# A change to a kernel

A Trainium2 kernel in raw Bass. Each change is traced through the code before it is run; then its result is given, and at the end why.

## The inputs

The reference program's inputs, by name, type and shape:

~~~text
x: float32 [8, 256, 256]
cond_1024: float32 [8, 256]
L0_cond_Wx: float32 [256, 1024]
L0_cond_Wh: float32 [256, 1024]
L0_cond_b: float32 [1024]
L1_cond_Wx: float32 [256, 256]
L1_cond_Wh: float32 [256, 256]
L1_cond_b: float32 [256]
L2_cond_gate_w: float32 [768, 4]
L2_cond_gate_b: float32 [4]
L2_cond_time_w: float32 [256, 8]
L2_cond_time_b: float32 [8]
L2_cond_ew1: float32 [4, 256, 1024]
L2_cond_eb1: float32 [4, 1024]
L2_cond_ew2: float32 [4, 1024, 256]
L2_cond_eb2: float32 [4, 256]
L2_cond_sw1: float32 [256, 1024]
L2_cond_sb1: float32 [1024]
L2_cond_sw2: float32 [1024, 256]
L2_cond_sb2: float32 [256]
L3_cond_Wx: float32 [256, 1024]
L3_cond_Wh: float32 [256, 1024]
L3_cond_b: float32 [1024]
~~~

## The kernel

This version passes the check below. Parts that the changes do not touch are left out, as marked.

~~~python
from contextlib import ExitStack
import concourse.bass as bass
from concourse import mybir
F32 = mybir.dt.float32
F16 = mybir.dt.float16
I32 = mybir.dt.int32
ALU = mybir.AluOpType
ACT = mybir.ActivationFunctionType
AX_X = mybir.AxisListType.X
P = 128
HALVES = 2
GATES = 4
PARTS = 2
GATE_COLUMN = (3, 1, 0, 2)
CANDIDATE = 3
BLOCK = 32
PASS = 2 * BLOCK
# ... lines 18 to 20 left out
TANH_SCALE = 0.7978845608028654
CUBIC = 0.044715
H_SCALE = 256.0
W_TOP = 2.0 ** 14
def cond_residual_kernel(nc, x, cond_1024, L0_Wx, L0_Wh, L0_b, L1_Wx, L1_Wh, L1_b, gate_w, gate_b, time_w, time_b,
                         ew1, eb1, ew2, eb2, sw1, sb1, sw2, sb2, L3_Wx, L3_Wh, L3_b, out):
    B, T, D = x.shape
    E, _, H = ew1.shape
    assert D == HALVES * P and B == 8 and T % PASS == 0 and L0_Wh.shape == (D, GATES * D)
    PASSES = T // PASS
    BLOCKS = T // BLOCK
    TOK = BLOCK * B
    COLS = HALVES * B
# ... lines 34 to 42 left out
    XTILES = TOK // P
# ... lines 44 to 73 left out
    with ExitStack() as ctx:
        def sb(name, shape, dt=F32):
            return ctx.enter_context(nc.sbuf_tensor(name, shape, dt))
        def psum(name):
            return ctx.enter_context(nc.psum_tensor(name, [P, 512], F32))
        def sem(name):
            return ctx.enter_context(nc.semaphore(name))
        wx = sb("wx", [P, HALVES, GATES * D])
        wh = sb("wh", [P, HALVES, GATES * D])
        wh16 = sb("wh16", [P, PARTS, HALVES, GATES * D], F16)
        wx1 = sb("wx1", [P, HALVES, D])
        wh1 = sb("wh1", [P, HALVES, D])
        wh1_16 = sb("wh1_16", [P, PARTS, HALVES, D], F16)
# ... lines 87 to 90 left out
        gate_w_sb = sb("gate_w_sb", [P, 3 * HALVES, E])
        time_w_sb = sb("time_w_sb", [P, HALVES, 2 * E])
        gate_b_sb = sb("gate_b_sb", [1, E])
        time_b_sb = sb("time_b_sb", [1, 2 * E])
        ident = sb("ident", [P, P])
        ones = sb("ones", [P, P])
        keep = sb("keep", [P, 2, T])
# ... lines 98 to 101 left out
        up_scale = sb("up_scale", [P, 3])
        up_half = sb("up_half", [P, 3])
        z_scale = sb("z_scale", [P, 3])
        ident_z = sb("ident_z", [P, 2, P])
# ... lines 106 to 112 stand in the diff
        cell = sb("cell", [P, HALVES, 1 + GATES, B])
        prod = sb("prod", [P, HALVES, 2, B])
        o_scaled = sb("o_scaled", [P, HALVES, B])
        tanh_c = sb("tanh_c", [P, HALVES, B])
        rnn_x = sb("rnn_x", [P, 2, BLOCK, HALVES, B])
        rnn_xz = sb("rnn_xz", [P, BLOCK, HALVES, B])
        rnn_h = sb("rnn_h", [P, 2, BLOCK, HALVES, B])
        rnn_h16 = sb("rnn_h16", [P, HALVES, PARTS, B], F16)
        first_rnn = sb("first_rnn", [P, COLS])
        first_h3 = sb("first_h3", [P, GATES * COLS])
        rnn_zt = sb("rnn_zt", [P, HALVES, B])
        rnn_zs = sb("rnn_zs", [P, HALVES, B])
        x1 = sb("x1", [P, T, HALVES, B])
# ... lines 126 to 130 left out
        gate_in = sb("gate_in", [P, 3, HALVES, B])
        gtmp = sb("gtmp", [P, COLS])
        silu = sb("silu", [P, COLS])
        gs = sb("gs", [B, 64])
        spread = sb("spread", [B, E, B])
        wb = sb("wb", [P, E, B])
        whf = wh[:].rearrange("p k n -> p (k n)")
        y_back = [whf[:, e * BANK:(e + 1) * BANK] for e in range(E)] + [wh1[:].rearrange("p k n -> p (k n)")]
        y_back = [a.rearrange("p (t h b) -> p t h b", h=HALVES, b=B) for a in y_back]
        x2 = rnn_x
# ... lines 141 to 153 stand in the diff
        expert_dma = [sem(f"expert_dma{e}") for e in range(NE)]
        consts, pool_c = sem("consts"), sem("pool_consts")
        vec_ps, vec_ready = sem("vec_ps"), sem("vec_ready")
        w_max_ready, w_top_ready, high_ready, wh_split, wh1_split = (
# ... lines 158 to 160 left out
        z_ready, zs_ready, gates_ready, prod_ready, cell_ready, o_ready, cell_tanh, h_parts, h_ready = (
            sem(n) for n in ("z_ready", "zs_ready", "gates_ready", "prod_ready", "cell_ready", "o_ready",
                             "cell_tanh", "h_parts", "h_ready"))
        rnn_x_ready, rnn_xz_ps, rnn_xz_ready = sem("rnn_x_ready"), sem("rnn_xz_ps"), sem("rnn_xz_ready")
        rnn_z_ready, rnn_zt_ready, rnn_zs_ready, rnn_tanh, rnn_h1_ready, rnn_h_ready = (
            sem(n) for n in ("rnn_z_ready", "rnn_zt_ready", "rnn_zs_ready", "rnn_tanh", "rnn_h1_ready", "rnn_h_ready"))
# ... lines 167 to 169 left out
        down_done, y_evac, y_masked, y_shared = sem("down_done"), sem("y_evac"), sem("y_masked"), sem("y_shared")
        g_dve, g_act, g_pe, g_chain, g_shifted = (
            sem(n) for n in ("gate_dve", "gate_act", "gate_pe", "gate_chain", "gate_shifted"))
        wb_ready = sem("wb_ready")
# ... lines 174 to 178 left out
            return vec[:, ROWS[name] + n:ROWS[name] + n + 1]
        def columns(name, n, start=0):
            return vec[:, ROWS[name] + start:ROWS[name] + start + n]
        def bias_over(name, n, start):
# ... lines 183 to 193 stand in the diff
            if isinstance(i, int) and not 0 <= PASS * i + s - BLOCK < T:
                return None
            t = s - BLOCK
            return t % BLOCK, (t // BLOCK) % 2, i * PASS + t, 2 * i + t // BLOCK
        def experts_a(i, s):
            if isinstance(i, int) and i == 0:
                return None
            if isinstance(i, int) and i == PASSES:
                return FAST, s, PASSES - 1
            return SLOW, s, i - 1
        FIRST_H3 = 20
        def experts_b(s):
            c = PASSES + s // SPREAD
            return (MIDDLE, s % SPREAD, c) if c < BLOCKS else None
        LOAD_SLOT = 24
        assert all(SPREAD * (c - PASSES + 1) < BLOCK * (c - 2) + LOAD_SLOT for c in range(PASSES, BLOCKS))
        def combine(ops, on, n, parity, k):
            flat = "p t h b -> p (t h) b"
            acc = x2[:, parity].rearrange(flat)
# ... lines 213 to 217 left out
            if n > 0 or k > 1:
                on.wait_ge(x2_sum, E * n + k - 1)
            ops.tensor_tensor(part[:].rearrange(flat), back, wb[:, k - 1, None, :].to_broadcast([P, 2 * BLOCK, B]),
                              ALU.mult).then_inc(x2_part, 1)
            on.wait_ge(x2_part, E * n + k)
            base = y_back[E].rearrange(flat) if k == 1 else acc
            ops.tensor_tensor(acc, base, part[:].rearrange(flat), ALU.add).then_inc(x2_sum, 1)
        @block.sync
        def _(sp):
            def at(v):
                return v if isinstance(v, int) else sp.snap(v)
# ... lines 229 to 260 left out
            sp.dma_start(gate_w_sb[:], gate_w.rearrange("(k p) n -> p k n", p=P)).then_inc(gate_params_in, 16)
            sp.dma_start(time_w_sb[:], time_w.rearrange("(k p) n -> p k n", p=P)).then_inc(gate_params_in, 16)
            sp.dma_start(gate_b_sb[:], gate_b.rearrange("(a n) -> a n", a=1)).then_inc(gate_params_in, 16)
# ... lines 264 to 292 left out
            def load_block(n):
                if n > 0:
                    sp.wait_ge(x2_sum, E * n)
# ... lines 296 to 309 left out
            for s in range(T):
# ... lines 311 to 315 left out
                if experts_b(s) is not None:
                    store_experts(*experts_b(s))
# ... lines 318 to 322 left out
        def _(pe):
            def mm(out_ap, lhsT, rhs, start, stop):
                return nc.tensor.matmul(out_ap, lhsT, rhs, start=start, stop=stop, skip_group_check=True)
            def tb(ap):
                return ap.rearrange("p (t b) -> p t b", b=B)
            def gate_column(gate, m):
                return GATE_COLUMN[gate] * D + m * P
            def transposes(n):
                pe.wait_ge(x_in, 16 * XTILES * (n + 1))
                for k in range(HALVES):
                    for j in range(XTILES):
                        last = nc.tensor.transpose(bulk[0][:, (XTILES * k + j) * P:(XTILES * k + j + 1) * P],
                                                   x_rows[:, j, k * P:(k + 1) * P], ident[:])
                last.then_inc(xT_ps, 1)
            def x_product(fill, r, rhs):
                j, k = r // HALVES, r % HALVES
                m, gate = fill // 2, 2 * (fill % 2) + j
                c = gate_column(gate, m)
                last = mm(tb(bulk[fill % 2][:, j * TOK:(j + 1) * TOK]), wx[:, k, c:c + P], rhs[:, :, k, :],
# ... lines 342 to 362 stand in the diff
                    last = mm(bank[:, n * B:(n + 1) * B], wh[:, k, c:c + P], cond_T()[:, k], k == 0, k == 1)
                if n == GATES * HALVES - 1:
                    last.then_inc(h0_z, 1)
            def rnn_step(slot, parity, done, c):
                if slot == 0:
                    pe.wait_ge(rnn_x_ready, c + 1)
                    for m in range(HALVES):
                        for k in range(HALVES):
                            last = mm(tb(bulk[1][:, m * TOK:(m + 1) * TOK]), wx1[:, k, m * P:(m + 1) * P],
                                      rnn_x[:, parity, :, k, :], k == 0, k == 1)
                    last.then_inc(rnn_xz_ps, 1)
                pe.wait_ge(rnn_h_ready, done + 1)
                for k in range(HALVES):
                    for m in range(HALVES):
                        for a in range(PARTS):
                            last = mm(z1[:, m * PARTS * B:(m + 1) * PARTS * B], wh1_16[:, a, k, m * P:(m + 1) * P],
                                      rnn_h16[:, k].rearrange("p a b -> p (a b)"), k == m == a == 0, k == a == 1)
                last.then_inc(rnn_z_ready, 1)
            def expert_products(win, w, c):
                for n in win.matmuls(w):
                    kind, q = items[n // MM_PER_ITEM]
                    r = n % MM_PER_ITEM
                    e, g = q // GPE, q % GPE
                    if kind == "up":
                        if r == 0 and q == 0:
                            pe.wait_ge(x1_ready, c + 1)
                        if r == 0 and q >= 2:
                            pe.wait_ge(u_ready, GROUPS * c + q - 1)
                        j, k = r // HALVES, r % HALVES
                        last = mm(tb(up_ps[q % 2][:, j * TOK:(j + 1) * TOK]),
                                  up_w[:, e, k, (GROUP * g + j) * P:(GROUP * g + j + 1) * P],
                                  x1[:, bass.ds(c * BLOCK, BLOCK), k, :], k == 0, k == 1)
                        if r == MM_PER_ITEM - 1:
                            last.then_inc(up_done, 1)
                    else:
                        if r == 0:
                            pe.wait_ge(hid_ready, GROUPS * c + q + 1)
                            if g == 0 and e > 0:
                                pe.wait_ge(y_evac, 2 * (NE * c + e))
                        m, j = r // GROUP, r % GROUP
                        last = mm(down_ps[:, m * TOK:(m + 1) * TOK],
                                  down_w[:, e, GROUP * g + j, m * P:(m + 1) * P],
                                  hid[:, q % 4, j * TOK:(j + 1) * TOK], g == 0 and r == 0,
                                  g == GPE - 1 and j == GROUP - 1)
                        if r == MM_PER_ITEM - 1 and g == GPE - 1:
                            last.then_inc(down_done, 1)
            pe.wait_ge(rows_in, 16 * (6 + 2 * GATES * HALVES))
            pe.wait_ge(consts, 2)
            nc.tensor.transpose(up_ps[0][:, 0:NROWS], rows[0:NROWS, :], ident[0:NROWS, 0:NROWS]).then_inc(vec_ps, 1)
            transposes(0)
# ... lines 413 to 419 stand in the diff
                if fill >= 2:
                    pe.wait_ge(xz_ready, fill - 1)
                for r in range(2 * HALVES):
                    x_product(fill, r, xT[:, 0])
            pe.wait_ge(w1_in, 32)
            for m in range(HALVES):
                for k in range(HALVES):
                    last = mm(z1[:, m * B:(m + 1) * B], wh1[:, k, m * P:(m + 1) * P], cond_T()[:, k], k == 0, k == 1)
            last.then_inc(rnn_z_ready, 1)
            pe.wait_ge(first_rnn_ready, 1)
# ... lines 430 to 436 stand in the diff
                    if r == 0:
                        if fill == 1 and with_rnn is not None:
                            pe.wait_ge(rnn_xz_ready, with_rnn + 1)
# ... lines 440 to 442 left out
            def body_a(i):
                for s in range(PASS if lstm_at(i) else BLOCK):
                    slot, parity = s % BLOCK, s // BLOCK
                    if lstm_at(i):
                        lstm_step(PASS * i + s, 1, slot)
                    if isinstance(i, int) and i == 0 and 0 <= s - FIRST_H3 < GATES * HALVES:
                        if s == FIRST_H3:
                            pe.wait_ge(wh_in, 32)
                        first_h(up_ps[0], s - FIRST_H3)
                    if slot == 0:
                        pe.wait_ge(xz_ready, FILLS * (2 * i + parity + 1))
                    r = rnn_at(i, s)
                    if r is not None:
                        rnn_step(*r)
                    if lstm_at(i):
                        n = 2 * i + parity + 1
                        if slot == 2:
                            transposes(n)
# ... lines 461 to 473 stand in the diff
            pe.wait_ge(h0_added, 2)
            with pe.Fori(1, PASSES) as i:
                body_a(i)
            body_a(PASSES)
            pe.wait_ge(gate_params_in, 64)
# ... lines 479 to 491 stand in the diff
            for fill in range(FILLS):
                if fill >= 2:
                    pe.wait_ge(xz_ready, FILLS * XB + fill - 1)
                for r in range(2 * HALVES):
# ... lines 496 to 502 stand in the diff
                    for k in range(HALVES):
                        half = B // XTILES
                        last = nc.tensor.transpose(
                            bulk[0][:, j * D + k * P:j * D + (k + 1) * P],
                            x3[:, k, half * j:half * (j + 1)].rearrange("p b t -> p (b t)"), ident[:])
                last.then_inc(out_ps, 1)
            for s in range(T):
                n, slot = divmod(s, BLOCK)
                parity, last_block = n % 2, n == BLOCKS - 1
                lstm_step(T + s, 2, slot)
# ... lines 513 to 515 left out
                    out_transposes(n - 1)
                if not last_block:
                    if slot == PRODUCTS_SLOT:
                        pe.wait_ge(x2_sum, E * (n + 2))
# ... lines 520 to 543 stand in the diff
            def expert_steps(win, w, c):
                for q in range(GROUPS):
                    if w == win.tanh[q]:
                        act.wait_ge(poly_done, GROUPS * c + q + 1)
                        nc.scalar.activation(inner[:, q % 2], inner[:, q % 2], ACT.Tanh,
                                             scale=TANH_SCALE).then_inc(th_done, 1)
                for e in range(NE):
                    if w == win.out[e]:
                        act.wait_ge(down_done, NE * c + e + 1)
                        act.wait_ge(expert_dma[e], 32 + 16 * c)
                        for m in range(HALVES):
                            bias = column("eb2", HALVES * e + m) if e < E else column("sb2", m)
                            nc.scalar.activation(y[:, e, :, m, :],
                                                 down_ps[:, m * TOK:(m + 1) * TOK].rearrange("p (t b) -> p t b", b=B),
                                                 ACT.Identity, bias=bias, scale=0.5).then_inc(y_evac, 1)
                for q in range(GROUPS):
                    if w == win.square[q]:
# ... lines 561 to 563 left out
                        nc.scalar.activation(inner[:, q % 2], u[:, q % 4], ACT.Square,
                                             scale=CUBIC ** 0.5).then_inc(sq_ready, 1)
            act.wait_ge(vec_ready, 1)
            nc.scalar.activation(silu[:], columns("cond", COLS), ACT.Sigmoid).then_inc(g_act, 1)
            def body_a(i):
                for s in range(PASS if lstm_at(i) else BLOCK):
                    if lstm_at(i):
                        lstm_gates(PASS * i + s, 0)
                    r = rnn_at(i, s)
                    if r is not None:
                        rnn_step(*r)
                    if lstm_at(i):
                        lstm_cell(PASS * i + s)
                    if experts_a(i, s) is not None:
                        expert_steps(*experts_a(i, s))
# ... lines 579 to 590 left out
        def _(dve):
            chained = [0]
            def then(ins):
                chained[0] += 1
                ins.then_inc(g_chain, 1)
                dve.wait_ge(g_chain, chained[0])
            def find_max(n, w):
                nc.vector.tensor_reduce(w_max[:, n:n + 1], w[:].rearrange("p k n -> p (k n)"), AX_X, ALU.max,
                                        apply_absolute_value=True).then_inc(w_max_ready, 1)
            def find_scale(n):
                one = slice(n, n + 1)
                dve.wait_ge(w_top_ready, n + 1)
                then(nc.vector.tensor_scalar(w_pow[:, one], w_top[:, one], 2.0 ** -100, None, ALU.max))
                then(nc.vector.tensor_scalar(w_pow[:, one].bitcast(I32), w_pow[:, one].bitcast(I32), 0x7F800000, None,
                                             ALU.bitwise_and))
                then(nc.vector.reciprocal(w_inv[:, one], w_pow[:, one]))
                then(nc.vector.tensor_scalar(up_scale[:, one], w_inv[:, one], W_TOP, None, ALU.mult))
                then(nc.vector.tensor_scalar(up_half[:, one], up_scale[:, one], 0.5, None, ALU.mult))
                then(nc.vector.tensor_scalar(z_scale[:, one], up_scale[:, one], H_SCALE, None, ALU.mult))
                nc.vector.tensor_scalar(unscale[:, one], w_pow[:, one], 1.0 / (W_TOP * H_SCALE), None, ALU.mult)
                if n != 1:
                    nc.vector.tensor_scalar(ident_z[:, n // 2], ident[:], z_scale[:, one], None, ALU.mult)
# ... lines 613 to 617 left out
            def split_high(n, w, w16):
                one = slice(n, n + 1)
                for factor, cols in weight_parts(n):
                    last = nc.vector.tensor_scalar(w16[:, 0, :, cols], w[:, :, cols], factor[:, one], None, ALU.mult)
                return last
            def split_low(n, w, w16, done):
                one = slice(n, n + 1)
                for factor, cols in weight_parts(n):
                    last = nc.vector.scalar_tensor_tensor(w16[:, 1, :, cols], w[:, :, cols], factor[:, one],
                                                          w16[:, 0, :, cols], ALU.mult, ALU.subtract)
                last.then_inc(done, 1)
            def split_weights(n, w, w16, done):
                find_scale(n)
                then(split_high(n, w, w16))
# ... lines 632 to 667 stand in the diff
                    for m in range(HALVES):
                        last = nc.vector.tensor_scalar(
                            rnn_xz[:, :, m, :], bulk[1][:, m * TOK:(m + 1) * TOK].rearrange("p (t b) -> p t b", b=B),
                            column("L1_b", m), None, ALU.add)
                    last.then_inc(rnn_xz_ready, 1)
                    dve.wait_ge(rnn_xz_ready, c + 1)
                    if isinstance(c, int) and c == 0:
                        then(nc.vector.tensor_tensor(rnn_xz[:, 0].rearrange("p h b -> p (h b)"),
                                                     rnn_xz[:, 0].rearrange("p h b -> p (h b)"), first_rnn[:],
                                                     ALU.add))
                zp = z1[:, 0:COLS * PARTS].rearrange("p (n a b) -> p n a b", a=PARTS, b=B)
# ... lines 679 to 694 stand in the diff
                    last = nc.vector.tensor_copy(
                        xT[:, parity, :, k, :].rearrange("p t b -> p b t"),
                        bulk[0][:, k * TOK:(k + 1) * TOK].rearrange("p (b t) -> p b t", t=BLOCK))
                last.then_inc(xT_ready, 1)
            def take_xz(n, fill, parity, bias):
                m, gate = fill // 2, 2 * (fill % 2)
                dve.wait_ge(xz_ps, FILLS * n + fill + 1)
# ... lines 702 to 708 stand in the diff
            def next_products(n, slot, parity, bias):
                fill, r = divmod(slot - PRODUCTS_SLOT, 5)
                if 0 <= fill < FILLS and r == 4:
                    take_xz(n, fill, parity, bias)
            def expert_steps(win, w, c):
                for q in range(GROUPS):
                    if w == win.hid[q]:
                        dve.wait_ge(th_done, GROUPS * c + q + 1)
                        nc.vector.scalar_tensor_tensor(hid[:, q % 4], inner[:, q % 2], 1.0, u[:, q % 4],
                                                       ALU.add, ALU.mult).then_inc(hid_ready, 1)
                for q in range(GROUPS):
                    if w == win.up[q]:
                        dve.wait_ge(up_done, GROUPS * c + q + 1)
                        e, g = q // GPE, q % GPE
                        bias = bias_over("eb1", GROUP, e * TILES + g * GROUP) if e < E else \
                            bias_over("sb1", GROUP, g * GROUP)
                        nc.vector.tensor_tensor(u[:, q % 4].rearrange("p (j n) -> p j n", j=GROUP),
                                                up_ps[q % 2][:].rearrange("p (j n) -> p j n", j=GROUP),
                                                bias, ALU.add).then_inc(u_ready, 1)
# ... lines 728 to 734 left out
            split_weights(0, wh, wh16, wh_split)
            dve.wait_ge(vec_ready, 1)
            for fill in range(FILLS):
# ... lines 738 to 744 stand in the diff
            nc.vector.tensor_copy(first_rnn[:], z1[:, 0:COLS]).then_inc(first_rnn_ready, 1)
            nc.vector.memset(rnn_h16[:], 0.0).then_inc(rnn_h_ready, 1)
            def sum_span(n):
                a, b_ = SPANS[n]
                return nc.vector.reduce_sum(sums[:, n].rearrange("p h b -> p (h b)"),
                                            x1[:, a:b_].rearrange("p t h b -> p (h b) t"), AX_X)
            def in_drain(s):
                if s == 1:
                    find_scale(2)
                elif s == 4:
                    split_high(2, wh, wh16).then_inc(high_ready, 1)
                elif s == 7:
                    dve.wait_ge(high_ready, 1)
                    split_low(2, wh, wh16, wh_split)
                elif s in (10, 13):
                    assert SPANS[1][1] <= T - BLOCK
                    dve.wait_ge(x1_ready, BLOCKS - 1)
                    sum_span((s - 10) // 3)
            def body_a(i):
                for s in range(PASS if lstm_at(i) else BLOCK):
                    slot, parity = s % BLOCK, s // BLOCK
# ... lines 766 to 780 stand in the diff
                            nc.vector.tensor_copy(first_h3[:], up_ps[0][:, 0:GATES * COLS]).then_inc(h0_added, 1)
                            dve.wait_ge(wh_in, 32)
                            find_max(2, wh)
                        if slot == 3:
# ... lines 785 to 791 stand in the diff
                                                           ALU.add).then_inc(rnn_x_ready, 1)
                    if r is not None and r[0] == BLOCK - 1:
                        _, rparity, done, c = r
                        dve.wait_ge(rnn_tanh, done + 1)
                        nc.vector.tensor_tensor(x1[:, bass.ds(c * BLOCK, BLOCK)].rearrange("p t h b -> p (t h b)"),
                                                rnn_x[:, rparity].rearrange("p t h b -> p (t h b)"),
                                                rnn_h[:, rparity].rearrange("p t h b -> p (t h b)"),
                                                ALU.add).then_inc(x1_ready, 1)
                    if experts_a(i, s) is not None:
                        expert_steps(*experts_a(i, s))
                    if not lstm_at(i):
# ... lines 803 to 808 left out
            then(sum_span(2))
            head, wrist, proprio = (sums[:, n] for n in range(3))
            lengths = [b_ - a for a, b_ in SPANS]
            then(nc.vector.tensor_tensor(gate_in[:, 1], head, proprio, ALU.add))
            then(nc.vector.tensor_tensor(gate_in[:, 2], wrist, proprio, ALU.add))
            then(nc.vector.tensor_tensor(gate_in[:, 0], gate_in[:, 1], wrist, ALU.add))
            then(nc.vector.tensor_scalar(gate_in[:, 0], gate_in[:, 0], 1.0 / T, None, ALU.mult))
            then(nc.vector.tensor_scalar(gate_in[:, 1], gate_in[:, 1], 1.0 / (lengths[0] + lengths[2]), None, ALU.mult))
            then(nc.vector.tensor_scalar(gate_in[:, 2], gate_in[:, 2], 1.0 / (lengths[1] + lengths[2]), None, ALU.mult))
            dve.wait_ge(g_act, 1)
            then(nc.vector.tensor_tensor(gtmp[:], silu[:], columns("cond", COLS), ALU.mult))
            nc.vector.tensor_copy(silu[:].rearrange("p (h b) -> p h b", h=HALVES),
                                  gtmp[:].rearrange("p (b h) -> p h b", h=HALVES)).then_inc(g_dve, 1)
            dve.wait_ge(g_pe, 1)
            mod, logits, shifted, expd = gs[:, 0:8], gs[:, 16:20], gs[:, 8:12], gs[:, 12:16]
            score, rank, top, wgt = gs[:, 20:24], gs[:, 24:28], gs[:, 28:32], gs[:, 32:36]
# ... lines 825 to 831 stand in the diff
            dve.wait_ge(g_act, 2)
            then(nc.vector.reduce_sum(gs[:, 41:42], expd, AX_X))
            then(nc.vector.reciprocal(gs[:, 42:43], gs[:, 41:42]))
            then(nc.vector.tensor_scalar(score, expd, gs[:, 42:43], None, ALU.mult))
            then(nc.vector.memset(rank, 0.0))
            for j in range(E):
                s_j = score[:, j:j + 1]
                if j > 0:
                    then(nc.vector.scalar_tensor_tensor(rank[:, 0:j], score[:, 0:j], s_j, rank[:, 0:j],
                                                        ALU.is_lt, ALU.add))
                if j < E - 1:
                    then(nc.vector.scalar_tensor_tensor(rank[:, j + 1:E], score[:, j + 1:E], s_j, rank[:, j + 1:E],
                                                        ALU.is_le, ALU.add))
            then(nc.vector.scalar_tensor_tensor(top, rank, 2.0, score, ALU.is_lt, ALU.mult))
            then(nc.vector.reduce_sum(gs[:, 43:44], top, AX_X))
            then(nc.vector.tensor_scalar(gs[:, 44:45], gs[:, 43:44], 1e-8, None, ALU.add))
            then(nc.vector.reciprocal(gs[:, 45:46], gs[:, 44:45]))
            then(nc.vector.tensor_scalar(wgt, top, gs[:, 45:46], None, ALU.mult))
# ... lines 850 to 856 stand in the diff
            XB = BLOCKS + 1
            for fill in range(FILLS):
                take_xz(XB, fill, 0, "L3_b")
            dve.wait_ge(xz_ready, FILLS * (XB + 1))
            dve.wait_ge(h0_added, 2)
            add_first_h(first_h3[:])
            start_lstm()
            def take_out(n):
                dve.wait_ge(out_ps, n + 1)
                if n > 0:
                    dve.wait_ge(stored, 16 * XTILES * n)
                nc.vector.tensor_copy(out_rows[:].rearrange("p j d -> p (j d)"), bulk[0][:]).then_inc(out_ready, 1)
# ... lines 869 to 883 stand in the diff
                            x2[:, parity, :, m, :].rearrange("p t b -> p b t"), ALU.mult, ALU.add)
                    last.then_inc(x3_ready, 1)
                if experts_b(s) is not None:
                    expert_steps(*experts_b(s))
            take_out(BLOCKS - 1)
        @block.gpsimd
        def _(pool):
            nc.gpsimd.memset(ident[:], 0.0).then_inc(pool_c, 1)
            nc.gpsimd.memset(ones[:], 1.0).then_inc(consts, 1)
# ... lines 893 to 906 left out
            def expert_steps(win, w, c):
                for q in range(GROUPS):
                    if w == win.square[q]:
# ... lines 910 to 912 left out
                        nc.gpsimd.tensor_tensor(v, v, u[:, q % 4], ALU.mult).then_inc(pool_chain, 1)
                        pool.wait_ge(pool_chain, n + 1)
                        nc.gpsimd.tensor_tensor(v, v, u[:, q % 4], ALU.add).then_inc(poly_done, 1)
                for e in (1, 2, E):
                    if w == win.out[e]:
                        pool.wait_ge(y_evac, 2 * (NE * c + e + 1))
                        if e < E:
                            mask = keep[:, e - 1, bass.ds(c * BLOCK, BLOCK)]
                            nc.gpsimd.tensor_tensor(
                                y[:, e].rearrange("p t h b -> p t (h b)"), y[:, e].rearrange("p t h b -> p t (h b)"),
                                mask[:, :, None].to_broadcast([P, BLOCK, COLS]), ALU.mult).then_inc(y_masked, 1)
                        else:
                            nc.gpsimd.tensor_tensor(
                                y[:, e].rearrange("p t h b -> p (t h b)"), y[:, e].rearrange("p t h b -> p (t h b)"),
                                x1[:, bass.ds(c * BLOCK, BLOCK)].rearrange("p t h b -> p (t h b)"),
                                ALU.add).then_inc(y_shared, 1)
# ... lines 929 to 937 left out
            pool.wait_ge(wb_ready, 1)
# ... lines 939 to 963 left out
~~~

## The check

Each version is built for the chip and then run in the instruction-level simulator with its race detector on. The run must end, and the outputs must be finite and agree with the reference within bounds. A version can fail by a data race, a semaphore race, a deadlock, NaN or inf, wrong values, a read of memory that it has not written, or a refusal by the build. The simulator fills memory that was never written with NaN and refuses most reads of bytes that still belong to an earlier tile.

## Change 1, to the kernel above

~~~diff
--- before.py
+++ after.py
@@ -106,7 +106,7 @@
         unscale = sb("unscale", [P, 3])
         x_rows = sb("x_rows", [P, XTILES, D])
         xT = sb("xT", [P, 2, BLOCK, HALVES, B])
-        xz = sb("xz", [P, 2, BLOCK, HALVES, GATES, B])
+        xz = sb("xz", [P, 2, HALVES, BLOCK, GATES, B])
         h_seq = sb("h_seq", [P, BLOCK, HALVES, B])
         h16 = sb("h16", [P, HALVES, PARTS, B], F16)
         zs = sb("zs", [P, HALVES, GATES, B])
@@ -141,13 +141,11 @@
         part = sb("part", [P, BLOCK, HALVES, B])
         x3 = sb("x3", [P, HALVES, B, BLOCK])
         out_rows = sb("out_rows", [P, XTILES, D])
-        z_even = psum("z_even")
+        z_banks = [psum("z_half0"), psum("z_half1")]
         z1 = psum("z_rnn")
         up_ps = [psum("up0"), psum("up1")]
         down_ps = psum("down")
         bulk = [psum("bulk0"), psum("bulk1")]
-        spare = psum("spare")
-        z_banks = [z_even, spare]
         y_dram = nc.dram_tensor("expert_out", [BLOCKS, 1 + NE, P, BANK], F32, kind="Internal").ap()
         rows_in, x_in, wx_in, wh_in, w1_in, gate_params_in = (
             sem(n) for n in ("rows_in", "x_in", "wx_in", "wh_in", "w1_in", "gate_params_in"))
@@ -183,11 +181,12 @@
             return columns(name, n, start)[:, :, None].to_broadcast([P, n, TOK])
         def cond_T():
             return columns("cond", COLS).rearrange("p (b h) -> p h b", h=HALVES)
-        assert 4 * GATES * COLS * PARTS == 512 and BLOCK % 8 == 0
-        def z_of(slot):
-            at_ = slot % 4 * GATES * COLS * PARTS
-            return z_banks[slot // 4 % 2][:, at_:at_ + GATES * COLS * PARTS].rearrange("p (n a b) -> p n a b",
-                                                                                      a=PARTS, b=B)
+        LAID = 8
+        Z_COLS = GATES * PARTS * B
+        assert LAID * Z_COLS == 512 and BLOCK % LAID == 0
+        def z_of(slot, m):
+            first = slot % LAID * Z_COLS
+            return z_banks[m][:, first:first + Z_COLS].rearrange("p (g a b) -> p g a b", a=PARTS, b=B)
         def lstm_at(i):
             return not (isinstance(i, int) and i == PASSES)
         def rnn_at(i, s):
@@ -342,21 +341,25 @@
                           k == 0, k == HALVES - 1)
                 if r == 2 * HALVES - 1:
                     last.then_inc(xz_ps, 1)
-            def lay_xz(parity, slot, lstm):
-                out_z = z_banks[slot // 4 % 2][:].rearrange("p (n a b) -> p n a b", a=PARTS, b=B)[:, :, 0]
-                mm(out_z, ident_z[:, lstm], xz[:, parity, slot:slot + 4].rearrange("p t h g b -> p (t h g) b"),
-                   True, False)
+            def lay_xz(parity, slot, lstm, steps):
+                if not (isinstance(steps, int) and steps == 0):
+                    pe.wait_ge(zs_ready, HALVES * steps)
+                for m in range(HALVES):
+                    out_z = z_banks[m][:].rearrange("p (n a b) -> p n a b", a=PARTS, b=B)[:, :, 0]
+                    mm(out_z, ident_z[:, lstm], xz[:, parity, m, slot:slot + LAID].rearrange("p t g b -> p (t g) b"),
+                       True, False)
             def lstm_step(step, starts, slot):
-                zp = z_of(slot).rearrange("p n a b -> p n (a b)")
-                pe.wait_ge(h_ready, step + starts)
                 for k in range(HALVES):
+                    pe.wait_ge(h_ready, HALVES * (step + starts - 1) + k + 1)
                     for m in range(HALVES):
+                        zp = z_of(slot, m).rearrange("p g a b -> p g (a b)")
                         for gate in range(GATES):
-                            n, c = GATES * m + gate, gate_column(gate, m)
+                            c = gate_column(gate, m)
                             for a in range(PARTS):
-                                last = mm(zp[:, n], wh16[:, a, k, c:c + P], h16[:, k].rearrange("p a b -> p (a b)"),
+                                last = mm(zp[:, gate], wh16[:, a, k, c:c + P], h16[:, k].rearrange("p a b -> p (a b)"),
                                           False, k == a == 1)
-                last.then_inc(z_ready, 1)
+                        if k == 1:
+                            last.then_inc(z_ready, 1)
             def first_h(bank, n):
                 c = gate_column(n % GATES, n // GATES)
                 for k in range(HALVES):
@@ -413,7 +416,7 @@
             pe.wait_ge(vec_ready, 1)
             pe.wait_ge(wh_in, 16)
             for n in range(GATES * HALVES):
-                first_h(spare, n)
+                first_h(down_ps, n)
             pe.wait_ge(wx_in, 16)
             pe.wait_ge(xT_ready, 1)
             for fill in range(FILLS):
@@ -430,7 +433,7 @@
             pe.wait_ge(wh1_split, 1)
             pe.wait_ge(wh_split, 1)
             pe.wait_ge(h0_added, 1)
-            lay_xz(0, 0, 0)
+            lay_xz(0, 0, 0, 0)
             def next_products(n, slot, rhs, with_rnn):
                 fill, r = divmod(slot - PRODUCTS_SLOT, 5)
                 if 0 <= fill < FILLS and r < 4:
@@ -461,13 +464,14 @@
                         if slot == PRODUCTS_SLOT:
                             pe.wait_ge(xT_ready, n + 1)
                         next_products(n, slot, xT[:, 1 - parity], None if r is None else r[3])
+                    if experts_a(i, s) is not None:
+                        expert_products(*experts_a(i, s))
+                    if lstm_at(i):
                         if slot == BLOCK - 1:
                             pe.wait_ge(xz_ready, FILLS * (n + 1))
-                            lay_xz(1 - parity, 0, 0)
-                        elif slot % 4 == 3:
-                            lay_xz(parity, slot + 1, 0)
-                    if experts_a(i, s) is not None:
-                        expert_products(*experts_a(i, s))
+                            lay_xz(1 - parity, 0, 0, PASS * i + s + 1)
+                        elif slot % LAID == LAID - 1:
+                            lay_xz(parity, slot + 1, 0, PASS * i + s + 1)
             body_a(0)
             for e in range(NE):
                 pe.wait_ge(expert_dma[e], 32)
@@ -479,13 +483,13 @@
             pe.wait_ge(rnn_xz_ready, BLOCKS)
             pe.wait_ge(g_dve, 1)
             for n in range(3 * HALVES):
-                mm(spare[0:B, 0:E], gate_in[:, n // HALVES, n % HALVES, :], gate_w_sb[:, n, :], n == 0, False)
-            mm(spare[0:B, 0:E], ones[0:1, 0:B], gate_b_sb[0:1, :], False, True)
+                mm(bulk[0][0:B, 0:E], gate_in[:, n // HALVES, n % HALVES, :], gate_w_sb[:, n, :], n == 0, False)
+            mm(bulk[0][0:B, 0:E], ones[0:1, 0:B], gate_b_sb[0:1, :], False, True)
             for n in range(HALVES):
                 mm(bulk[1][0:B, 0:2 * E], silu[:, n * B:(n + 1) * B], time_w_sb[:, n, :], n == 0, False)
             mm(bulk[1][0:B, 0:2 * E], ones[0:1, 0:B], time_b_sb[0:1, :], False, True).then_inc(g_pe, 1)
             pe.wait_ge(g_dve, 2)
-            mm(spare[:, 0:E * B], ones[0:B, :], spread[:].rearrange("p e b -> p (e b)"), True, True).then_inc(g_pe, 1)
+            mm(bulk[0][:, 0:E * B], ones[0:B, :], spread[:].rearrange("p e b -> p (e b)"), True, True).then_inc(g_pe, 1)
             XB = BLOCKS + 1
             pe.wait_ge(wx_in, 32)
             pe.wait_ge(x2_sum, E)
@@ -496,7 +500,7 @@
                     x_product(fill, r, x2[:, 0])
             pe.wait_ge(wh_split, 2)
             pe.wait_ge(h0_added, 3)
-            lay_xz(0, 0, 1)
+            lay_xz(0, 0, 1, T)
             def out_transposes(n):
                 pe.wait_ge(x3_ready, n + 1)
                 for j in range(XTILES):
@@ -520,24 +524,26 @@
                         if n > 0:
                             pe.wait_ge(out_ready, n)
                     next_products(XB + n + 1, slot, x2[:, 1 - parity], None)
-                if slot % 4 == 3 and slot < BLOCK - 1:
-                    lay_xz(parity, slot + 1, 1)
+                if experts_b(s) is not None:
+                    expert_products(*experts_b(s))
+                if slot % LAID == LAID - 1 and slot < BLOCK - 1:
+                    lay_xz(parity, slot + 1, 1, T + s + 1)
                 elif slot == BLOCK - 1 and not last_block:
                     pe.wait_ge(xz_ready, FILLS * (XB + n + 2))
-                    lay_xz(1 - parity, 0, 1)
-                if experts_b(s) is not None:
-                    expert_products(*experts_b(s))
+                    lay_xz(1 - parity, 0, 1, T + s + 1)
             out_transposes(BLOCKS - 1)
         @block.scalar
         def _(act):
             def lstm_gates(step, n):
-                act.wait_ge(zs_ready, step + 1)
-                nc.scalar.activation(cell[:, :, 1:1 + GATES].rearrange("p h g b -> p h (g b)"),
-                                     zs[:].rearrange("p h g b -> p h (g b)"), ACT.Tanh,
-                                     scale=unscale[:, n:n + 1]).then_inc(gates_ready, 1)
+                for m in range(HALVES):
+                    act.wait_ge(zs_ready, HALVES * step + m + 1)
+                    nc.scalar.activation(cell[:, m, 1:1 + GATES].rearrange("p g b -> p (g b)"),
+                                         zs[:, m].rearrange("p g b -> p (g b)"), ACT.Tanh,
+                                         scale=unscale[:, n:n + 1]).then_inc(gates_ready, 1)
             def lstm_cell(step):
-                act.wait_ge(cell_ready, step + 1)
-                nc.scalar.activation(tanh_c[:], cell[:, :, 0], ACT.Tanh, scale=0.5).then_inc(cell_tanh, 1)
+                for m in range(HALVES):
+                    act.wait_ge(cell_ready, HALVES * step + m + 1)
+                    nc.scalar.activation(tanh_c[:, m], cell[:, m, 0], ACT.Tanh, scale=0.5).then_inc(cell_tanh, 1)
             def rnn_step(slot, parity, done, c):
                 act.wait_ge(rnn_zs_ready, done + 1)
                 nc.scalar.activation(rnn_h[:, parity, slot], rnn_zs[:], ACT.Tanh).then_inc(rnn_tanh, 1)
@@ -632,36 +638,58 @@
                 split_low(n, w, w16, done)
             def start_lstm():
                 nc.vector.memset(cell[:, :, 0], 0.0)
-                nc.vector.memset(h16[:], 0.0).then_inc(h_ready, 1)
+                nc.vector.memset(h16[:], 0.0).then_inc(h_ready, HALVES)
             def add_first_h(product):
-                first = xz[:, 0, 0]
+                first = xz[:, 0, :, 0]
                 product = product.rearrange("p (h g b) -> p h g b", h=HALVES, g=GATES)
                 nc.vector.tensor_tensor(first[:, :, 0], first[:, :, 0], product[:, :, 0], ALU.add)
                 nc.vector.scalar_tensor_tensor(
                     first[:, :, 1:GATES].rearrange("p h g b -> p h (g b)"),
                     product[:, :, 1:GATES].rearrange("p h g b -> p h (g b)"), 0.5,
                     first[:, :, 1:GATES].rearrange("p h g b -> p h (g b)"), ALU.mult, ALU.add).then_inc(h0_added, 1)
-            def lstm_z(step, slot):
-                zp = z_of(slot)
-                dve.wait_ge(z_ready, step + 1)
-                nc.vector.reduce_sum(zs[:].rearrange("p h g b -> p (h g) b"), zp.rearrange("p n a b -> p n b a"),
-                                     AX_X).then_inc(zs_ready, 1)
-            def lstm_c(step):
-                dve.wait_ge(gates_ready, step + 1)
-                nc.vector.scalar_tensor_tensor(prod[:], cell[:, :, 2:4], 1.0, cell[:, :, 0:2], ALU.add,
+            def z_sum(step, slot, m):
+                dve.wait_ge(z_ready, HALVES * step + m + 1)
+                nc.vector.reduce_sum(zs[:, m], z_of(slot, m).rearrange("p g a b -> p g b a"), AX_X).then_inc(zs_ready, 1)
+            def gate_products(step, m):
+                dve.wait_ge(gates_ready, HALVES * step + m + 1)
+                nc.vector.scalar_tensor_tensor(prod[:, m], cell[:, m, 2:4], 1.0, cell[:, m, 0:2], ALU.add,
                                                ALU.mult).then_inc(prod_ready, 1)
-                dve.wait_ge(prod_ready, step + 1)
-                nc.vector.scalar_tensor_tensor(cell[:, :, 0], prod[:, :, 0], 0.5, prod[:, :, 1], ALU.mult,
+            def new_cell(step, m):
+                dve.wait_ge(prod_ready, HALVES * step + m + 1)
+                nc.vector.scalar_tensor_tensor(cell[:, m, 0], prod[:, m, 0], 0.5, prod[:, m, 1], ALU.mult,
                                                ALU.add).then_inc(cell_ready, 1)
-                nc.vector.tensor_scalar(o_scaled[:], cell[:, :, GATES], 1.0, H_SCALE / 2, ALU.add,
+            def output_gate(m):
+                nc.vector.tensor_scalar(o_scaled[:, m], cell[:, m, GATES], 1.0, H_SCALE / 2, ALU.add,
                                         ALU.mult).then_inc(o_ready, 1)
-            def lstm_h(step, slot):
-                dve.wait_ge(cell_tanh, step + 1)
-                dve.wait_ge(o_ready, step + 1)
-                nc.vector.tensor_tensor(h_seq[:, slot], o_scaled[:], tanh_c[:], ALU.mult).then_inc(h_parts, 1)
-                nc.vector.tensor_tensor(h16[:, :, 0], o_scaled[:], tanh_c[:], ALU.mult).then_inc(h_parts, 1)
-                dve.wait_ge(h_parts, 2 * (step + 1))
-                nc.vector.tensor_tensor(h16[:, :, 1], h_seq[:, slot], h16[:, :, 0], ALU.subtract).then_inc(h_ready, 1)
+            def h_high(step, slot, m):
+                dve.wait_ge(cell_tanh, HALVES * step + m + 1)
+                dve.wait_ge(o_ready, HALVES * step + m + 1)
+                nc.vector.tensor_tensor(h_seq[:, slot, m], o_scaled[:, m], tanh_c[:, m], ALU.mult).then_inc(h_parts, 1)
+                nc.vector.tensor_tensor(h16[:, m, 0], o_scaled[:, m], tanh_c[:, m], ALU.mult).then_inc(h_parts, 1)
+            def h_low(step, slot, m):
+                dve.wait_ge(h_parts, PARTS * (HALVES * step + m + 1))
+                nc.vector.tensor_tensor(h16[:, m, 1], h_seq[:, slot, m], h16[:, m, 0], ALU.subtract).then_inc(h_ready, 1)
+            def lstm_step(step, slot, rnn):
+                z_sum(step, slot, 0)
+                z_sum(step, slot, 1)
+                if rnn is not None:
+                    rnn_z(*rnn)
+                gate_products(step, 0)
+                if rnn is not None:
+                    rnn_sum(*rnn)
+                new_cell(step, 0)
+                gate_products(step, 1)
+                output_gate(0)
+                new_cell(step, 1)
+                output_gate(1)
+                h_high(step, slot, 0)
+                if rnn is not None:
+                    rnn_high(*rnn)
+                h_low(step, slot, 0)
+                h_high(step, slot, 1)
+                if rnn is not None:
+                    rnn_low(*rnn)
+                h_low(step, slot, 1)
             def rnn_z(slot, parity, done, c):
                 if slot == 0:
                     dve.wait_ge(rnn_xz_ps, c + 1)
@@ -679,16 +707,19 @@
                 dve.wait_ge(rnn_z_ready, done + 2)
                 nc.vector.scalar_tensor_tensor(rnn_zt[:], zp[:, :, 1], unscale[:, 1:2], rnn_xz[:, slot], ALU.mult,
                                                ALU.add).then_inc(rnn_zt_ready, 1)
+            def rnn_sum(slot, parity, done, c):
+                zp = z1[:, 0:COLS * PARTS].rearrange("p (n a b) -> p n a b", a=PARTS, b=B)
                 dve.wait_ge(rnn_zt_ready, done + 1)
                 nc.vector.scalar_tensor_tensor(rnn_zs[:], zp[:, :, 0], unscale[:, 1:2], rnn_zt[:], ALU.mult,
                                                ALU.add).then_inc(rnn_zs_ready, 1)
-            def rnn_split(slot, parity, done, c):
+            def rnn_high(slot, parity, done, c):
                 dve.wait_ge(rnn_tanh, done + 1)
-                h = rnn_h[:, parity, slot]
-                nc.vector.tensor_scalar(rnn_h16[:, :, 0], h, H_SCALE, None, ALU.mult).then_inc(rnn_h1_ready, 1)
+                nc.vector.tensor_scalar(rnn_h16[:, :, 0], rnn_h[:, parity, slot], H_SCALE, None,
+                                        ALU.mult).then_inc(rnn_h1_ready, 1)
+            def rnn_low(slot, parity, done, c):
                 dve.wait_ge(rnn_h1_ready, done + 1)
-                nc.vector.scalar_tensor_tensor(rnn_h16[:, :, 1], h, H_SCALE, rnn_h16[:, :, 0], ALU.mult,
-                                               ALU.subtract).then_inc(rnn_h_ready, 1)
+                nc.vector.scalar_tensor_tensor(rnn_h16[:, :, 1], rnn_h[:, parity, slot], H_SCALE, rnn_h16[:, :, 0],
+                                               ALU.mult, ALU.subtract).then_inc(rnn_h_ready, 1)
             def take_xT(n, parity):
                 dve.wait_ge(xT_ps, n + 1)
                 for k in range(HALVES):
@@ -702,7 +733,7 @@
                 for j in range(2):
                     half = (None, ALU.add) if gate + j == 0 else (0.5, ALU.add, ALU.mult)
                     last = nc.vector.tensor_scalar(
-                        xz[:, parity, :, m, gate + j, :],
+                        xz[:, parity, m, :, gate + j, :],
                         bulk[fill % 2][:, j * TOK:(j + 1) * TOK].rearrange("p (t b) -> p t b", b=B),
                         column(bias, GATES * m + gate + j), *half)
                 last.then_inc(xz_ready, 1)
@@ -738,7 +769,7 @@
                 take_xz(0, fill, 0, "L0_b")
             dve.wait_ge(h0_z, 1)
             dve.wait_ge(xz_ready, FILLS)
-            add_first_h(spare[:, 0:GATES * COLS])
+            add_first_h(down_ps[:, 0:GATES * COLS])
             start_lstm()
             split_weights(1, wh1, wh1_16, wh1_split)
             dve.wait_ge(rnn_z_ready, 1)
@@ -766,15 +797,11 @@
                     step = PASS * i + s
                     r = rnn_at(i, s)
                     if lstm_at(i):
-                        lstm_z(step, slot)
-                    if r is not None:
-                        rnn_z(*r)
+                        lstm_step(step, slot, r)
+                    elif r is not None:
+                        for part_ in (rnn_z, rnn_sum, rnn_high, rnn_low):
+                            part_(*r)
                     if lstm_at(i):
-                        lstm_c(step)
-                    if r is not None:
-                        rnn_split(*r)
-                    if lstm_at(i):
-                        lstm_h(step, slot)
                         n = 2 * i + parity + 1
                         if isinstance(i, int) and i == 0 and s == FIRST_H3 + GATES * HALVES:
                             dve.wait_ge(h0_z, 2)
@@ -785,7 +812,7 @@
                             take_xT(n, 1 - parity)
                         next_products(n, slot, 1 - parity, "L0_b")
                         if slot == BLOCK - 1:
-                            dve.wait_ge(h_parts, 2 * (step + 1))
+                            dve.wait_ge(h_parts, PARTS * HALVES * (step + 1))
                             flat = "p t h b -> p (t h b)"
                             nc.vector.scalar_tensor_tensor(rnn_x[:, parity].rearrange(flat), h_seq[:].rearrange(flat),
                                                            1 / H_SCALE, xT[:, parity].rearrange(flat), ALU.mult,
@@ -825,7 +852,7 @@
             one = gs[:, 40:41]
             then(nc.vector.tensor_copy(mod, bulk[1][0:B, 0:2 * E]))
             then(nc.vector.tensor_scalar(mod[:, 0:E], mod[:, 0:E], 1.0, None, ALU.add))
-            then(nc.vector.tensor_tensor(logits, spare[0:B, 0:E], mod[:, 0:E], ALU.mult))
+            then(nc.vector.tensor_tensor(logits, bulk[0][0:B, 0:E], mod[:, 0:E], ALU.mult))
             then(nc.vector.tensor_tensor(logits, logits, mod[:, E:2 * E], ALU.add))
             then(nc.vector.reduce_max(one, logits, AX_X))
             nc.vector.tensor_scalar(shifted, logits, one, None, ALU.subtract).then_inc(g_shifted, 1)
@@ -850,7 +877,7 @@
             nc.vector.tensor_tensor(spread[:], wgt[:, :, None].to_broadcast([B, E, B]),
                                     ident[0:B, None, 0:B].to_broadcast([B, E, B]), ALU.mult).then_inc(g_dve, 1)
             dve.wait_ge(g_pe, 2)
-            nc.vector.tensor_copy(wb[:].rearrange("p e b -> p (e b)"), spare[:, 0:E * B]).then_inc(wb_ready, 1)
+            nc.vector.tensor_copy(wb[:].rearrange("p e b -> p (e b)"), bulk[0][:, 0:E * B]).then_inc(wb_ready, 1)
             dve.wait_ge(wb_ready, 1)
             for k in range(1, NE):
                 combine(nc.vector, dve, 0, 0, k)
@@ -869,15 +896,13 @@
             for s in range(T):
                 n, slot = divmod(s, BLOCK)
                 parity = n % 2
-                lstm_z(T + s, slot)
-                lstm_c(T + s)
-                lstm_h(T + s, slot)
+                lstm_step(T + s, slot, None)
                 if slot == 2 and n > 0:
                     take_out(n - 1)
                 if n < BLOCKS - 1:
                     next_products(XB + n + 1, slot, 1 - parity, "L3_b")
                 if slot == BLOCK - 1:
-                    dve.wait_ge(h_parts, 2 * (T + s + 1))
+                    dve.wait_ge(h_parts, PARTS * HALVES * (T + s + 1))
                     for m in range(HALVES):
                         last = nc.vector.scalar_tensor_tensor(
                             x3[:, m], h_seq[:, :, m, :].rearrange("p t b -> p b t"), 1 / H_SCALE,
~~~

### Trace

1. The hunks in order.
   - `xz` becomes `[P, 2, HALVES, BLOCK, GATES, B]`, the same bytes in another order.
   - `z_even` and `spare` go; `z_half0` and `z_half1` come.
   - `z_of(slot, m)` lays 8 slots per bank, one bank per half.
   - `lay_xz` gains a `zs_ready` wait and loops over m. PE `lstm_step` waits on `h_ready` per k and increments `z_ready` per m.
   - `first_h` moves to `down_ps`, and the gate products move to `bulk[0]`.
   - `lay_xz` now follows `expert_products`.
   - ACT gates and cell are split per half.
   - DVE `start_lstm` adds 2 to `h_ready`, and DVE work is split per half and interleaved with the rnn.
   - `take_xz`, `add_first_h` and the `h_parts` waits are adapted.

2. PSUM count: z_half0, z_half1, z1, up0, up1, down, bulk0, bulk1 make 8 banks of 2 KiB, which is all there are. SBUF is unchanged.

3. Shapes. `Z_COLS` = 4·2·8 = 64, and 8·64 = 512, so the assert holds. In `lay_xz` the output is 32 groups of 8 columns with step 16, 256 in all. The right side is t=8, g=4, b=8, also 32×8. Slot t, gate g lands at 64t+16g, which is where `z_of(t, m)` looks. Slots 0, 8, 16 and 24 start a lay, and 24+8 = 32 stays in the block. `z_sum` reads `[P,4,8,2]` and writes `zs[:, m]` as `[P,4,8]`. The first-h slice `xz[:, 0, :, 0]` is `[P,2,4,8]`, whose g b runs are contiguous. `take_xz` writes `[P,32,8]` from 256 columns.

4. Written bits. Does the start matmul of `lay_xz` harm live sums? By the Trainium skill's page on PSUM it clears the bits of its whole bank. It then sets the a=0 columns, and a=1 stays clear. Each slot's first product thus adds to a=0 and overwrites a=1, and later ones add. Only the eight slots being laid are live, because the former eight are finished. Rows are full 128-wide, so no quadrant is partial.

5. Reuse of the same bank. The old code alternated banks; now the lay after slot 7 overwrites slots 0 to 7. PE waits `pe.wait_ge(zs_ready, HALVES * steps)` with steps = 8, so for 16. `zs_ready` gets two per step, hence both reads of step 7 are complete. At a middle trip i=1, s=31 gives steps 96 and a wait of 192. In the second LSTM the first lay waits 2T, and after s=7 it waits 2(T+8). The very first lay has steps = 0 and no wait, but these banks have no earlier user since `first_h` moved away.

6. PE and DVE in one bank at a time. For k=1, m=0 PE increments `z_ready` to 2s+1 and goes on to bank 1, while `z_sum(s, 0)` reads bank 0. The reader of bank 1 waits for 2s+2. PE returns to bank 0 either in `lay_xz` (closed in step 5) or in step s+1, which needs `h_ready` 2s+3, given by `h_low(s, 0)` after both `z_sum` calls. No collision there.

7. `h_ready` values. The start gives 2. Step 0 waits 1, then 2. Step s needs 2s+1 for k=0: 2 + 2(s-1) + 1 = 2s+1, exactly `h_low(s-1, 0)`. For k=1 it is 2s+2, `h_low(s-1, 1)`. At the second start the total is 2T+2, then 2T+4. Step T with starts=2 waits 2T+3 and 2T+4, both met only by the second memset.
   Is an increment of 2 on a memset legal? The Trainium skill's overview says that compute semaphores increment by 1, while `then_inc` takes a count. Whether the builder enforces the first is not shown, so a small doubt remains.

8. Overwriting `h16`. PE reads `h16[:, 0]` in k=0 and `h16[:, 1]` in k=1. Both `z_sum` calls wait up to `z_ready` 2s+2, the completion of the last such matmul, before `h_high` writes either half. PE may begin step s+1 on k=0 while DVE writes `h16[:, 1]`; those bytes are disjoint.

9. Same-engine reads after writes on DVE, for half m:
   - `new_cell` waits `prod_ready` 2s+m+1, with increments in the order m=0, m=1.
   - `output_gate(m)` follows `gate_products(m)`, which waited on `gates_ready`.
   - `h_high` waits `o_ready` and `cell_tanh` at 2s+m+1.
   - `h_low` waits `h_parts` 4s+2 and 4s+4; exactly 4s+2 increments stand before the first.
   - At step s+1 `gate_products` reads `cell[:, m, 0]`; the completed write is covered by the `cell_tanh` wait, since ACT waited on `cell_ready`.
   - The block-end read of `h_seq` waits 4(step+1), the full count.

10. ACT order. Gates 0 and 1, rnn tanh, cell 0 and cell 1 meet DVE's z0, z1, rnn_z, products 0, rnn_sum, cell 0, products 1, cell 1. The rnn tanh needs `rnn_zs_ready`, given by `rnn_sum`, which waits on nothing from cell tanh. `h_high(0)` needs cell tanh 0, after the rnn tanh. No cycle. ACT rewrites `zs`-derived cell slots at s+1 only after `zs_ready` from a DVE instruction behind all readers, and the `zs` rewrite follows DVE's `gates_ready` waits.

11. rnn pieces. `rnn_sum` waits `rnn_zt_ready`, `rnn_high` waits `rnn_tanh`, and `rnn_low` waits `rnn_h1_ready`. All waits of the old functions survive. The pass without an LSTM calls the four in order. PE rewrites z1 only after `rnn_h_ready`, behind both z1 reads.

12. Moved lay on PE. Can `expert_products` before the lay stall? Its waits are on DVE, ACT and Pool expert work, whose LSTM part of step s needs only `z_ready` of step s, already issued by PE. Nobody waits on the lay itself. The lay's `xz_ready` at slot 31 comes from `take_xz` calls in the same or earlier slots, as before. The `xz` rewrite follows `xz_ps` from PE products issued behind the lays that read it.

13. `down_ps` for the first h. DVE reads it in `add_first_h`, then `h0_added`; PE waits `pe.wait_ge(h0_added, 1)` before any expert down product. The new bank is therefore free.

14. `bulk[0]` for the gates. Its former users are xT transposes and fills 0 and 2. In `body_a(PASSES)` at slot 0 PE waits `xz_ready` for FILLS·(BLOCKS+1), so the last evacuation of that bank is finished. No transposes or products follow in that body, since `lstm_at` is false. DVE reads logits after `g_pe` 1. The spread product waits `g_dve` 2, behind that read. `wb` is copied after `g_pe` 2, and the next x products wait `pe.wait_ge(x2_sum, E)`, which comes after `wb_ready` is awaited on DVE. Closed on both sides.

15. Second loop. Its lays at s%8 = 7, its `h_parts` 4(T+s+1) and its `z_ready` 2(T+s)+m+1 all continue the counts of the first LSTM. The ACT loop that calls `lstm_gates` there is left out; its signature is unchanged.

16. Weighing. No fault was met. The riskiest new access is the lay over a bank whose old slots DVE has just read, closed by `pe.wait_ge(zs_ready, HALVES * steps)`. The remaining doubts are the increment of 2 in `start_lstm` and left-out lines that might count a doubled semaphore. The forecast is that the version passes.

Verdict before the run: it passes the check (chance of passing: 86 in 100).

### Result

The version passed the check.

## Why change 1 passed

A near version failed with a data race:

~~~text
PsumBankConflict: PSUM bank conflict (core 0): PE WRITE(down) and the earlier Activation READ(down) both use PSUM bank 5, partitions 0-31, and nothing orders them: the earlier instruction is Activation instruction #1481 and engine PE is only synchronized with Activation instructions through #1479.
Prior Instruction I-19222 : ACT Activation out=[dt.float32@y_set+2056:[[2560, 128], [16, 32], [1, 8]]] in=[dt.float32@down_set+256:[[512, 128], [1, 256]], dt.float32@vec_set+49:[[128, 128], [1, 1]], 0.5, 0] func=ActivationFunctionType.Identity  update:S[y_evac]++1
[cut]
~~~

From that version to this one:

~~~diff
--- before.py
+++ after.py
@@ -484,11 +484,11 @@
             pe.wait_ge(g_dve, 1)
             for n in range(3 * HALVES):
-                mm(down_ps[0:B, 0:E], gate_in[:, n // HALVES, n % HALVES, :], gate_w_sb[:, n, :], n == 0, False)
-            mm(down_ps[0:B, 0:E], ones[0:1, 0:B], gate_b_sb[0:1, :], False, True)
+                mm(bulk[0][0:B, 0:E], gate_in[:, n // HALVES, n % HALVES, :], gate_w_sb[:, n, :], n == 0, False)
+            mm(bulk[0][0:B, 0:E], ones[0:1, 0:B], gate_b_sb[0:1, :], False, True)
             for n in range(HALVES):
                 mm(bulk[1][0:B, 0:2 * E], silu[:, n * B:(n + 1) * B], time_w_sb[:, n, :], n == 0, False)
             mm(bulk[1][0:B, 0:2 * E], ones[0:1, 0:B], time_b_sb[0:1, :], False, True).then_inc(g_pe, 1)
             pe.wait_ge(g_dve, 2)
-            mm(down_ps[:, 0:E * B], ones[0:B, :], spread[:].rearrange("p e b -> p (e b)"), True, True).then_inc(g_pe, 1)
+            mm(bulk[0][:, 0:E * B], ones[0:B, :], spread[:].rearrange("p e b -> p (e b)"), True, True).then_inc(g_pe, 1)
             XB = BLOCKS + 1
             pe.wait_ge(wx_in, 32)
@@ -853,5 +853,5 @@
             then(nc.vector.tensor_copy(mod, bulk[1][0:B, 0:2 * E]))
             then(nc.vector.tensor_scalar(mod[:, 0:E], mod[:, 0:E], 1.0, None, ALU.add))
-            then(nc.vector.tensor_tensor(logits, down_ps[0:B, 0:E], mod[:, 0:E], ALU.mult))
+            then(nc.vector.tensor_tensor(logits, bulk[0][0:B, 0:E], mod[:, 0:E], ALU.mult))
             then(nc.vector.tensor_tensor(logits, logits, mod[:, E:2 * E], ALU.add))
             then(nc.vector.reduce_max(one, logits, AX_X))
@@ -878,5 +878,5 @@
                                     ident[0:B, None, 0:B].to_broadcast([B, E, B]), ALU.mult).then_inc(g_dve, 1)
             dve.wait_ge(g_pe, 2)
-            nc.vector.tensor_copy(wb[:].rearrange("p e b -> p (e b)"), down_ps[:, 0:E * B]).then_inc(wb_ready, 1)
+            nc.vector.tensor_copy(wb[:].rearrange("p e b -> p (e b)"), bulk[0][:, 0:E * B]).then_inc(wb_ready, 1)
             dve.wait_ge(wb_ready, 1)
             for k in range(1, NE):
~~~

Removing `spare` moves the gate products to another bank, and this is where the change could most easily have broken. The version puts them in `bulk[0]`, which DVE alone empties. In `body_a(PASSES)`, PE passes `pe.wait_ge(xz_ready, FILLS * (2 * i + parity + 1))`, which is FILLS·(BLOCKS+1) and covers the last evacuation. `pe.wait_ge(g_dve, 1)` then follows as well.

The near version used `down_ps`, which ACT empties. The ACT instruction named in the message reads `down` at offset 256 and writes `y` at offset 2056, so it is the m=1 evacuation of e=4, the shared expert. PE was synchronized only through #1479 and the read is #1481. The printed `y_evac` waits before the gate products are those in `expert_products`, `pe.wait_ge(y_evac, 2 * (NE * c + e))`; the last asks with e = 4 and so stops at the evacuations of e = 3. No printed wait there covers those of e = 4. The PE writer is not named; it is likely the first gate product.

The message gives the deciding rule, and the PSUM skill page agrees: two engines must not use one bank and quadrant unordered. In the old kernel `spare` was a z bank that DVE emptied, so this ACT read could not meet it.

The shared z banks hold too. `pe.wait_ge(zs_ready, HALVES * steps)` keeps each `lay_xz` after the very first behind both sums of the previous step; the very first has no earlier sums to wait for.

On a chip. No chip run of this version is shown, and a pass in the simulator leaves that open.

The trace in hindsight. The forecast was right. Step 14 decided it: it finds the last users of `bulk[0]` and closes them with the `xz_ready` wait, the exact place where the near version broke. Step 5 closes the other real risk, the bank laid again. Step 16 ranks the lay as riskiest; the near run shows that the gate bank was at least as delicate. The result settles step 7's doubt for the build and the simulator: `then_inc(h_ready, HALVES)` on a memset is accepted. Step 15 rested on the left-out ACT loop of the second LSTM, and step 16 names left-out counts; the pass shows that they fit in this check.

To carry over. When a PSUM bank is removed and its small users move to another bank, list each engine that reads the new bank and find the wait on the writer's engine that covers its last read; a wait on a different reader's semaphore does not, unless that reader had itself been ordered behind that read, for example by a wait for it or for a later compute instruction of the engine that made it.
